# A change to a kernel

A Trainium2 kernel in raw Bass. Each change is traced through the code before it is run; then its result is given, and at the end why.

## The inputs

From the reference program:

~~~python
kernel_name = 'mk_prb_d1_jaxref_r8_455eb1'
~~~

The reference program's inputs, by name, type and shape:

~~~text
L0_attn_hidden_states: float32 [1, 1024, 512]
L0_attn_in_proj_w: float32 [18560, 512]
L0_attn_conv_w: float32 [10240, 1, 4]
L0_attn_conv_b: float32 [10240]
L0_attn_dt_bias: float32 [128]
L0_attn_A_log: float32 [128]
L0_attn_D: float32 [128]
L0_attn_norm_w: float32 [8192]
L0_attn_out_proj_w: float32 [512, 8192]
L0_ffn_c1_w: float32 [16, 512]
L0_ffn_c2_w: float32 [1792, 16]
L0_ffn_w1: float32 [1792, 512]
L0_ffn_w2t: float32 [1792, 512]
~~~

## The kernel

This version passes the check below. Parts that the changes do not touch are left out, as marked.

~~~python
from contextlib import ExitStack
import concourse.bass as bass
from concourse import mybir
F32 = mybir.dt.float32
BF16 = mybir.dt.bfloat16
F32R = mybir.dt.float32r
ALU = mybir.AluOpType
ACT = mybir.ActivationFunctionType
AX = mybir.AxisListType
P = 128
L = 1024
HID = 512
KT = HID // P
NH = 128
HD = 64
DIN = NH * HD
G = 8
N = 128
CW = 4
HG = NH // G
GC = HG * HD
XT = GC // P
WT = XT + 2
HALVES = 2
TH = L // HALVES
CH = TH // P
NT = L // P
# ... lines 28 to 31 left out
RANK = 16
FT = INTER // P
# ... lines 34 to 39 stand in the diff
SLOTS = CH + 2
TURN_TILES = [([], [])] * (SLOTS - 1) + [([], list(range(WT)))]
TURN_LOADS = [[]] * (SLOTS - 1) + [list(range(AHEAD, WT + AHEAD))]
def bc(ap, axis, shape):
    return ap.unsqueeze(axis).broadcast_to(shape)
def build(nc, hidden, wz, wx, wdt, cw, cb, dt_bias, a_log, d_skip, norm_w, wout, c1, c2, w1, w2, out):
    sets = ExitStack()
    with sets:
        def sb(ctx, name, shape, dt=F32):
            return ctx.enter_context(nc.sbuf_tensor(name, shape, dt))
        def pb(ctx, name, shape, dt=F32):
# ... lines 51 to 59 stand in the diff
        halo_dram = nc.dram_tensor("halo_scratch", [G, P, WT * (CW - 1)], F32, kind="Internal").ap()
        acc = sb(sets, "acc", [P, CH, HID])
        xnp = sb(sets, "xnp", [P, 2, KT, TH], F32R)
        ident = sb(sets, "ident", [P, P])
        upper = sb(sets, "upper", [P, 2, P])
        epsc = sb(sets, "epsc", [P, 1])
        wxs = sb(sets, "wxs", [P, 2, KT, P])
# ... lines 67 to 77 stand in the diff
        xnz = sb(ctx, "xnz", [P, KT, TH])
        xn1 = sb(ctx, "xn1", [P, KT, TH])
# ... lines 80 to 96 left out
        v = sb(ctx, "v", [P, NT, NH])
        av = sb(ctx, "av", [P, NT, NH])
        dt = sb(ctx, "dt", [P, NT, NH])
        cs = sb(ctx, "cs", [P, NT, NH])
# ... lines 101 to 107 stand in the diff
        s_late = sem("p_late")
        s_const = sem("p_const")
# ... lines 110 to 121 left out
        s_csT = sem("p_csT")
# ... lines 123 to 130 left out
        s_htc = sem("p_htc")
        s_o = sem("p_o")
# ... lines 133 to 138 stand in the diff
        def normed(t):
            return (xnz if t < CH else xn1)[:, :, (t % CH) * P:(t % CH + 1) * P]
        block = ctx.enter_context(nc.Block())
        @block.sync
        def _(sp):
# ... lines 144 to 146 left out
            sp.dma_start(dtb[:], bc(dt_bias, 0, [P, NH])).then_inc(s_w["dt"], 16)
            sp.dma_start(aneg[:], bc(a_log, 0, [P, NH])).then_inc(s_w["dt"], 16)
# ... lines 149 to 153 left out
            for t in range(2):
                sp.dma_start(wxs[:, t], wx[t]).then_inc(d_wx[t], 16)
# ... lines 156 to 173 stand in the diff
            pool.memset(ident[:], 0.0).then_inc(s_pool, 1)
            pool.memset(upper[:], 1.0).then_inc(s_pool, 1)
            pool.memset(epsc[:], EPS).then_inc(s_const, 1)
            pool.wait_ge(s_pool, 2)
            pool.affine_select(out=ident[:], in_=ident[:], compare_op=ALU.not_equal, fill=1.0, base=0,
                               pattern=[[-1, P]], channel_multiplier=1).then_inc(s_const, 1)
            pool.affine_select(out=upper[:, 0, :], in_=upper[:, 0, :], compare_op=ALU.is_ge, fill=0.0, base=0,
                               pattern=[[1, P]], channel_multiplier=-1).then_inc(s_const, 1)
            pool.iota(ramp[:], pattern=[[-1, BLK]], base=BLK, channel_multiplier=0,
# ... lines 183 to 188 stand in the diff
            act.wait_ge(s_bn, 2 * NT)
            act.activation(rstd[:], mv[:, :, 1], ACT.Sqrt, bias=epsc[:, 0:1]).then_inc(s_std, 1)
            for t in range(NT):
                act.wait_ge(s_xt, t + 1)
                act.activation(normed(t),
                               banks[t % 2][:, 0:HID].rearrange("p (k c) -> p k c", k=KT),
                               ACT.Copy).then_inc(s_xnT, 1)
            act.activation(xnp[:, 0], xnz[:], ACT.Copy).then_inc(s_part, 1)
            act.wait_ge(s_w["dt"], 48)
            act.activation(aneg[:], aneg[:], ACT.Exp).then_inc(s_dact, 1)
# ... lines 199 to 202 left out
            for half in range(2):
                act.wait_ge(s_r, half + 1)
                act.activation(tT[:, half * 512:(half + 1) * 512], banks[3][0:RANK, half * 512:(half + 1) * 512],
                               ACT.Copy).then_inc(s_rc, 1)
            for half in range(HALVES):
                act.wait_ge(s_csm, NT + half + 1)
                act.activation(csT[:, half * CH:(half + 1) * CH, :],
                               banks[1][:, half * 512:(half + 1) * 512].rearrange("p (t c) -> p t c", t=CH),
                               ACT.Copy).then_inc(s_csT, 1)
            def tables(half):
# ... lines 213 to 219 stand in the diff
                                   ACT.Exp).then_inc(s_tab, 1)
            tables(0)
            for t in range(NT):
# ... lines 223 to 232 left out
        def _(dve):
# ... lines 234 to 277 left out
            for t in range(NT):
                dve.wait_ge(s_csm, t + 1)
                dve.tensor_copy(cs[:, t, :], banks[t % 2][:, 0:P]).then_inc(s_cs, 1)
                dve.tensor_copy(tot[:, t, :], banks[t % 2][:, P:2 * P]).then_inc(s_cs, 1)
                dve.wait_ge(s_cs, 3 * t + 2)
                dve.tensor_tensor(av[:, t, :], tot[:, t, :], cs[:, t, :], ALU.subtract).then_inc(s_cs, 1)
            dve.wait_ge(s_cs, 3 * NT)
            dve.tensor_scalar(av[:], av[:], 0.0, None, ALU.min).then_inc(s_cs, 1)
            def tables(half):
# ... lines 287 to 297 stand in the diff
            for t in range(NT):
                inter = [banks[b][:].rearrange("p (a c) -> p a c", a=2)[:, :, 0:FN] for b in range(2)]
# ... lines 300 to 334 left out
        def _(pe):
# ... lines 336 to 394 left out
            for t in range(NT):
# ... lines 396 to 403 left out
                for n, b in enumerate((1, 0)):
                    pe.wait_ge(s_htc, 2 * t + n + 1)
                    if t + 1 < NT:
                        gate(t + 1, b)
                    pe.wait_ge(s_w["w2b" if b else "w2a"], 16)
                    for f in range(7 * b, 7 * b + 7):
                        last = pe.matmul(banks[2][:, 0:HID], hmT[:, f, :], w2s[:, f, :],
# ... lines 411 to 417 stand in the diff
        stage = sb(ctx, "stage", [P, GC])
# ... lines 419 to 421 left out
        raw = sb(ctx, "raw", [P, 2, CW - 1 + TH])
        conv = sb(ctx, "conv", [P, 2, TH])
        cws = sb(ctx, "cws", [P, 2, WT, CW])
# ... lines 425 to 433 stand in the diff
        xdt = sb(ctx, "xdt", [P, GC])
# ... lines 435 to 439 left out
        gb = sb(ctx, "gb", [P, 2, 2, P])
# ... lines 441 to 443 left out
        d_tab = [sem(f"d_tab{p}") for p in range(2)]
# ... lines 445 to 447 left out
        d_cs = [sem(f"d_cs{b}") for b in range(2)]
# ... lines 449 to 451 left out
        w_hi, w_lo = sem("w_hi"), sem("w_lo")
        d_out, d_acc_in = sem("d_out"), sem("d_acc_in")
        tile_mm, tile_raw, tile_tap, tile_conv, tile_silu = (
            sem(x) for x in ("tile_mm", "tile_raw", "tile_tap", "tile_conv", "tile_silu"))
        conv_step = sem("conv_step")
        g_mm, z_mm, xt_mm, yd_mm, st_mm, yo_mm, yt_mm, o_mm = (
# ... lines 458 to 465 stand in the diff
        passed = sem("passed")
        tileb = banks[0]
        zb, xb, yb = banks[1], banks[2], banks[3]
        def done(count, k):
            return count + (k + 1 + CREDIT)
# ... lines 471 to 474 left out
        def units(eng, body, first_tiles):
            if first_tiles:
                for t in range(WT):
                    first_tiles(t)
            for half in range(HALVES):
                with eng.Fori(0, G // 2 - 1) as i:
                    for p in range(2):
                        body(half, i, p, half)
                for p in range(2):
                    body(half, G // 2 - 1, p, half if p == 0 else half + 1)
        def counts(eng, half, i, p):
            pair = i + half * (G // 2)
            if not isinstance(pair, int):
                pair = eng.snap(pair)
            u = pair * 2 + p
            return pair, u, pair * (2 * CH) + p * CH, pair * (2 * WT) + (p + 1) * WT
        block = ctx.enter_context(nc.Block())
        def group_of_next(half, i, p):
            g = i * 2 + p + 1
            return g % G if isinstance(g, int) else g
# ... lines 495 to 500 stand in the diff
                if isinstance(row, int):
                    row %= G * WT
                sp.wait_ge(w_lo, done(w0, t - 2))
                sp.dma_start(wxs[:, w % 2], wx[row]).then_inc(d_wx[w % 2], 16)
            def load_conv(g, par, nhalf, w0):
                sp.wait_ge(tile_conv, done(w0, -1))
                sp.dma_start(cws[:, par], cw[g]).then_inc(d_cw[par], 16)
                sp.dma_start(cbs[:, par], cb[g]).then_inc(d_cw[par], 16)
                if nhalf == 1:
# ... lines 510 to 523 stand in the diff
                sp.dma_start(stage[:], wz[g, :, k]).then_inc(d_wz, 16)
            def leave(half, q0, c):
# ... lines 526 to 528 left out
                if half == 0:
                    sp.wait_ge(d_out, 16 * (c + 1))
                    sp.dma_start(acc[:, c, :], rest_dram[:, c * HID:(c + 1) * HID]).then_inc(d_acc_in, 16)
# ... lines 532 to 539 stand in the diff
                    load_gate(0, 0, t - (WT - 2))
            def body(half, i, p, nhalf):
                pair, u, q0, w0 = counts(sp, half, i, p)
                g = i * 2 + p
                ng = group_of_next(half, i, p)
# ... lines 545 to 551 stand in the diff
                        sp.dma_start(wos[:], wout[g]).then_inc(d_wo, 16)
                        sp.dma_start(nws[:], norm_w[g]).then_inc(d_wo, 16)
                        if half == 1:
                            sp.wait_ge(st_up, done(q0, -1))
                            sp.dma_start(state[:, 0], state_dram[g]).then_inc(d_state_in, 16)
                    if s == 0 and half == 0:
                        sp.wait_ge(tile_tap, done(w0, -1))
                        sp.dma_start(halo_dram[g], halo[:, p].rearrange("p t c -> p (t c)")).then_inc(d_halo_out, 16)
                    if s == 1:
# ... lines 561 to 565 left out
                        elif after < HALVES * G:
                            load_conv(after % G, p, after // G, w0)
                    if s == 2 and more:
                        sp.wait_ge(o_acc, done(q0, -1))
# ... lines 570 to 577 stand in the diff
                        pieces = {CH: (0, 1), CH + 1: (2, 3)}
# ... lines 579 to 593 left out
                    if s == CH + 1 and half == 0:
                        sp.wait_ge(st_up, done(q0, CH - 1))
                        sp.dma_start(state_dram[g], state[:, 0]).then_inc(d_state_out, 16)
                    if s > CH - 2 and isinstance(g, int) and g == G - 1:
                        leave(half, q0, s - (CH - 1))
                if isinstance(g, int) and g == G - 1:
                    leave(half, q0, CH - 1)
            units(sp, body, None)
            sp.wait_ge(d_out, 16 * NT)
            sp.wait_ge(d_state_out, 16 * (G + 1))
# ... lines 604 to 611 stand in the diff
                pe.wait_ge(tile_raw, done(w0, t - 2))
                for k in range(KT):
                    for a, b in ((0, 0), (0, 1), (1, 0)):
                        last = pe.matmul(tileb[:, (w % 2) * 512:(w % 2) * 512 + TH], wxp[:, w % 2, a, k, :],
# ... lines 616 to 622 stand in the diff
                    if nhalf < HALVES:
                        for t in ts:
                            project(w0, 1 - p, t)
                tiles, loads = plan(half, nhalf)
                for s in range(SLOTS):
                    if s < CH:
# ... lines 629 to 636 stand in the diff
                        project_next(tiles[s][0])
                    if s >= 2:
# ... lines 639 to 641 left out
                        pe.wait_ge(x_tok, done(q0, min(s - 1, CH - 1)))
                        for k in range(XT):
                            last = pe.transpose(xb[:, k * P:(k + 1) * P], y[:, k * P:(k + 1) * P], ident[:])
                        last.then_inc(yt_mm, 1)
# ... lines 646 to 669 left out
                    if 1 <= s <= CH:
# ... lines 671 to 685 left out
                        if c == 0:
                            if half == 0:
                                pe.wait_ge(st_zero, u + 1)
                            else:
                                pe.wait_ge(d_state_in, (u + (1 - G)) * 16)
                        else:
                            pe.wait_ge(st_up, done(q0, c - 1))
                        if s == 1:
                            pe.wait_ge(z_gate, done(q0, 0))
                        else:
                            pe.wait_ge(o_acc, done(q0, s - 2))
                        for b in range(2):
# ... lines 698 to 703 stand in the diff
                        else:
                            pe.wait_ge(yT_cp, done(q0, -1))
                            pe.wait_ge(tile_silu, done(w0, -1))
                        for k in range(XT):
# ... lines 708 to 713 stand in the diff
                        else:
                            pe.wait_ge(o_acc, done(q0, -1))
                            pe.wait_ge(wz_lo, (u + 1) * KT)
                        for b in range(2):
                            for k in range(KT):
                                for m, x in ((0, 0), (0, 1), (1, 0)):
                                    last = pe.matmul(zb[:, b * 512:(b + 1) * 512], xnp[:, m, k, tok],
# ... lines 721 to 730 stand in the diff
                w = par * WT + t
                act.wait_ge(tile_mm, done(w0, t))
                act.wait_ge(tile_conv, done(w0, t - 2))
                act.wait_ge(tile_tap, done(w0, t - 2))
                act.activation(raw[:, w % 2, CW - 1:], tileb[:, (w % 2) * 512:(w % 2) * 512 + TH],
                               ACT.Copy).then_inc(tile_raw, 1)
            def split(pair, w0, par, t):
                w = par * WT + t
                act.wait_ge(d_wx[w % 2], (pair * WT + (w // 2 + 1)) * 16)
                act.wait_ge(tile_mm, done(w0, t - 2))
                act.activation(wxp[:, w % 2, 0], wxs[:, w % 2], ACT.Copy).then_inc(w_hi, 1)
            def silu_tile(w0, q0, par, t):
                w = par * WT + t
                act.wait_ge(tile_conv, done(w0, t))
                if q0 is not None:
                    act.wait_ge(yo_mm, done(q0, -1))
                act.activation(xT[par][:, t, :], conv[:, w % 2, :], ACT.Silu).then_inc(tile_silu, 1)
            def split_gate(n, z0, k):
                act.wait_ge(d_wz, (n + (k + 1)) * 16)
# ... lines 750 to 758 stand in the diff
                    split(0, 0, 0, 1)
                copy_raw(0, 0, t)
                split(0, 0, 0, t + 2)
                if t:
                    silu_tile(0, None, 0, t - 1)
                if t >= WT - KT:
# ... lines 765 to 771 stand in the diff
                more = nhalf < HALVES
                turn = nhalf == 1 and half == 0
                tiles, loads = plan(half, nhalf)
                for s in range(SLOTS):
                    if more and s <= CH:
# ... lines 777 to 792 left out
                    if more and s >= CH:
                        if turn and s == CH:
                            act.wait_ge(z_mm, done(q0, CH - 1))
                            for n in range(2):
                                act.wait_ge(d_stage, 16 * (n + 1))
                                act.activation(xnp[:, 0, 2 * n:2 * n + 2].rearrange("p k t -> p (k t)"), stage[:],
                                               ACT.Copy).then_inc(xn_hi, 1)
                        if s == CH:
                            split_gate((u + 1) * KT, q0, 0)
# ... lines 802 to 808 stand in the diff
                        act.wait_ge(o_acc, done(q0, c - 4))
                        act.wait_ge(x_lo, done(q0, min(s - 1, CH - 1)))
                        act.activation(xdt[:], y[:], ACT.Square, accum_out=ssq[:, c:c + 1]).then_inc(y_sq, 1)
                        act.wait_ge(y_sq, done(q0, c))
                        act.activation(rn[:, c:c + 1], ssq[:, c:c + 1], ACT.Ln, scale=1.0 / GC,
                                       bias=epsc[:, 0:1]).then_inc(rn_step, 1)
                        act.wait_ge(rn_step, q0 + (c + 1))
# ... lines 816 to 828 stand in the diff
                        act.wait_ge(y_sum, done(q0, s - 2))
                        act.activation(xtok[:, s % 2], xb[:], ACT.Copy).then_inc(x_tok, 1)
                    if more and s == CH:
                        split_gate((u + 1) * KT, q0, 1)
                    if more:
                        for t in tiles[s][1]:
                            copy_raw(w0, 1 - p, t)
                            if splits(half, i, p, t):
# ... lines 837 to 844 stand in the diff
                    if s < CH:
                        act.wait_ge(z_mm, done(q0, s))
                        act.wait_ge(y_gate, done(q0, s - 1))
                        act.activation(gates[:], zb[:], ACT.Silu).then_inc(z_gate, 1)
# ... lines 849 to 858 stand in the diff
                w = par * WT + t
                if t == 0:
                    pool.wait_ge(d_cw[par], (pair + 1) * 32)
                    if half == 1:
                        pool.wait_ge(d_halo_in[par], (pair + (1 - G // 2)) * 16)
                pool.wait_ge(tile_raw, done(w0, t))
                pool.wait_ge(tile_silu, done(w0, t - 2))
# ... lines 866 to 868 left out
                else:
                    pool.tensor_copy(raw[:, w % 2, 0:CW - 1], halo[:, par, t, :])
                pool.tensor_scalar(conv[:, w % 2], raw[:, w % 2, CW - 1:], cws[:, par, t, CW - 1:CW],
                                   cbs[:, par, t:t + 1], ALU.mult, ALU.add).then_inc(tile_tap, 1)
            def split(w0, par, t):
# ... lines 874 to 892 stand in the diff
                more = nhalf < HALVES
                tiles, loads = plan(half, nhalf)
                for s in range(SLOTS):
                    if more:
                        for t in tiles[s][0]:
# ... lines 898 to 908 stand in the diff
                        pool.wait_ge(y_dg, done(q0, c))
                        pool.tensor_tensor(y[:], y[:], xtok[:, c % 2], ALU.add).then_inc(y_sum, 1)
                    if more:
# ... lines 912 to 915 left out
                    if s < CH:
                        pool.wait_ge(x_tok, done(q0, s))
# ... lines 918 to 931 left out
                    if s == 1:
                        pool.wait_ge(d_wo, (u + 1) * 32)
                        ready(pool)
                        for k in range(XT):
                            last = pool.tensor_scalar(wos[:, k, :], wos[:, k, :], nws[:, k:k + 1], 1.0,
                                                      ALU.mult, ALU.mult)
                        last.then_inc(wo_norm, 1)
            units(pool, body, first)
# ... lines 940 to 946 stand in the diff
                dve.wait_ge(tile_tap, done(w0, t))
                for k in range(CW - 1):
                    if k:
                        dve.wait_ge(conv_step, w0 * 2 + (2 * t + k))
                    last = dve.scalar_tensor_tensor(out=conv[:, w % 2], in0=raw[:, w % 2, k:k + TH],
                                                    scalar=cws[:, par, t, k:k + 1], in1=conv[:, w % 2],
                                                    op0=ALU.mult, op1=ALU.add)
                    last.then_inc(conv_step if k < CW - 2 else tile_conv, 1)
# ... lines 955 to 963 stand in the diff
                if half == HALVES - 1 and c == CH - 1:
# ... lines 965 to 968 left out
                dve.wait_ge(yo_mm, done(q0, c))
                dve.wait_ge(yt_mm, done(q0, c - 1))
                dve.wait_ge(y_sq, done(q0, c - 1))
# ... lines 972 to 974 left out
            def add_out(q0, half, c):
                if half == 1:
                    dve.wait_ge(d_acc_in, 16 * (c + 1))
                dve.wait_ge(o_mm, done(q0, c))
                dve.wait_ge(y_rn, done(q0, c))
                dve.wait_ge(o_acc, done(q0, c - 1))
                dve.scalar_tensor_tensor(out=acc[:, c, :], in0=zb[:, 0:HID], scalar=rn[:, c:c + 1],
                                         in1=acc[:, c, :], op0=ALU.mult, op1=ALU.add).then_inc(o_acc, 1)
            def first(t):
# ... lines 984 to 991 stand in the diff
                turn = nhalf == 1 and half == 0
                tiles, loads = plan(half, nhalf)
# ... lines 994 to 1000 stand in the diff
                                          upper[:].rearrange("p a c -> p (a c)"), ALU.mult).then_inc(g_cp, 1)
# ... lines 1002 to 1009 stand in the diff
                            dve.wait_ge(st_zero, u + 1)
                        if c == 0 and half == 1:
                            dve.wait_ge(d_state_in, (u + (1 - G)) * 16)
                        dve.wait_ge(st_up, done(q0, c - 1))
                        dve.wait_ge(yo_mm, done(q0, c - 1))
# ... lines 1015 to 1025 left out
                    if 1 <= s <= CH:
                        c = s - 1
                        dve.wait_ge(yd_mm, done(q0, c))
                        dve.wait_ge(x_d, done(q0, c))
                        dve.tensor_tensor(xtok[:, c % 2], yb[:], xtok[:, c % 2], ALU.add).then_inc(y_dg, 1)
                    if s == 1:
                        take_state(q0, half, p, 0)
                    if more and s == 1:
                        for t in tiles[s][0]:
# ... lines 1035 to 1045 stand in the diff
                                dve.wait_ge(xn_hi, n + 1)
                                dve.tensor_tensor(xnp[:, 1, 2 * n:2 * n + 2].rearrange("p k t -> p (k t)"), stage[:],
                                                  xnp[:, 0, 2 * n:2 * n + 2].rearrange("p k t -> p (k t)"),
                                                  ALU.subtract).then_inc(xn_lo, 1)
# ... lines 1050 to 1115 left out
~~~

## The check

Each version is built for the chip and then run in the instruction-level simulator with its race detector on. The run must end, and the outputs must be finite and agree with the reference within bounds. A version can fail by a data race, a semaphore race, a deadlock, NaN or inf, wrong values, a read of memory that it has not written, or a refusal by the build. The simulator fills memory that was never written with NaN and refuses most reads of bytes that still belong to an earlier tile.

## Change 1, to the kernel above

~~~diff
--- before.py
+++ after.py
@@ -34,6 +34,9 @@
 FN = INTER // 4
 TABS = 4
 CREDIT = 4
+PARTS = 3
+TAB = 16 * (2 + PARTS)
+SEG = PARTS * HG
 TILES = [([0], [1]), ([2], [3]), ([4], []), ([], [5]), ([], [6, 7]), ([8], [9])]
 LOADS = [[4, 5], [6, 7], [8], [9], [10, 11], [12, 13]]
 AHEAD = 4
@@ -51,9 +54,8 @@
             return ctx.enter_context(nc.psum_tensor(name, shape, dt))
         def sem(name):
             return sets.enter_context(nc.semaphore(name))
-        cs_dram = nc.dram_tensor("cs_scratch", [NT, NH, P], F32, kind="Internal").ap()
+        cs_dram = nc.dram_tensor("cs_scratch", [PARTS, NH, L], BF16, kind="Internal").ap()
         tab_dram = nc.dram_tensor("tab_scratch", [HALVES, G, P, TABS * CH * HG], F32, kind="Internal").ap()
-        cst_dram = nc.dram_tensor("csj_scratch", [HALVES, G, P, CH * HG], F32, kind="Internal").ap()
         state_dram = nc.dram_tensor("state_scratch", [G, P, GC], F32, kind="Internal").ap()
         xn_dram = nc.dram_tensor("xn_scratch", [2, P, 2 * TH], F32, kind="Internal").ap()
         rest_dram = nc.dram_tensor("rest_scratch", [P, CH * HID], F32, kind="Internal").ap()
@@ -67,11 +69,11 @@
         d_wx = [sem(f"d_wx{b}") for b in range(2)]
         banks = [pb(sets, f"bank{i}", [P, 1024]) for i in range(4)]
         prologue(nc, sb, sem, banks, xn_dram, xnp, acc, ident, upper, epsc, hidden, wdt, dt_bias, a_log, c1, c2, w1, w2,
-                 cs_dram, tab_dram, cst_dram, rest_dram, wx, wxs, d_wx)
+                 cs_dram, tab_dram, rest_dram, wx, wxs, d_wx)
         scan(nc, sb, sem, banks, wxs, d_wx, xn_dram, xnp, acc, ident, upper, epsc, wz, wx, cw, cb, d_skip, norm_w, wout,
-             cs_dram, tab_dram, cst_dram, rest_dram, state_dram, halo_dram, out)
+             cs_dram, tab_dram, rest_dram, state_dram, halo_dram, out)
 def prologue(nc, sb, sem, banks, xn_dram, xnp, acc, ident, upper, epsc, hidden, wdt, dt_bias, a_log, c1, c2, w1, w2,
-             cs_dram, tab_dram, cst_dram, rest_dram, wx, wxs, d_wx):
+             cs_dram, tab_dram, rest_dram, wx, wxs, d_wx):
     TT = G * HG
     with ExitStack() as ctx:
         rest = sb(ctx, "rest", [P, CH, HID])
@@ -101,7 +103,7 @@
         tot = sb(ctx, "tot", [P, NT, NH])
         csT = sb(ctx, "csT", [P, NT, P])
         tabs = sb(ctx, "tabs", [P, G, TABS, CH, HG])
-        csj = sb(ctx, "csj", [P, G, CH, HG])
+        csb = sb(ctx, "csb", [P, PARTS, L], BF16)
         s_hid = [sem(f"p_hid{t}") for t in range(NT)]
         s_w = {k: sem(f"p_w_{k}") for k in ("w1", "w2a", "w2b", "c", "dt")}
         s_spill = sem("p_spill")
@@ -133,6 +135,7 @@
         s_add = sem("p_add")
         s_pool = sem("p_pool")
         s_part = sem("p_part")
+        s_seg = sem("p_seg")
         high = banks[2]
         def residual(t):
             return acc[:, t, :] if t < CH else rest[:, t - CH, :]
@@ -156,18 +159,16 @@
             sp.wait_ge(s_xnT, NT)
             sp.dma_start(xn_dram.rearrange("a p f -> p a f"), xn1[:].rearrange("p (a k) t -> p a (k t)", a=2)
                          ).then_inc(s_late, 16)
-            sp.wait_ge(s_csT, 2)
-            sp.dma_start(cs_dram.rearrange("t h p -> h t p"), csT[:]).then_inc(s_spill, 16)
+            sp.wait_ge(s_seg, 2 * PARTS - 1)
+            sp.dma_start(cs_dram.rearrange("m h t -> h m t"), csb[:]).then_inc(s_spill, 16)
             for half in range(HALVES):
                 sp.wait_ge(s_tab, 5 * (half + 1))
                 sp.dma_start(tab_dram[half].rearrange("g p f -> p g f"),
                              tabs[:].rearrange("p g a c h -> p g (a c h)")).then_inc(s_spill, 16)
-                sp.dma_start(cst_dram[half].rearrange("g p f -> p g f"),
-                             csj[:].rearrange("p g c h -> p g (c h)")).then_inc(s_spill, 16)
-                sp.wait_ge(s_spill, 16 * (1 + 2 * (half + 1)))
+                sp.wait_ge(s_spill, 16 * (1 + (half + 1)))
             sp.wait_ge(s_add, NT)
             sp.dma_start(rest_dram, rest[:].rearrange("p c n -> p (c n)")).then_inc(s_spill, 16)
-            sp.wait_ge(s_spill, 16 * (2 + 2 * HALVES))
+            sp.wait_ge(s_spill, 16 * (2 + HALVES))
             sp.wait_ge(s_late, 16)
         @block.gpsimd
         def _(pool):
@@ -183,6 +184,15 @@
                       allow_small_or_imprecise_dtypes=True).then_inc(s_const, 1)
             pool.wait_ge(s_part, 1)
             pool.tensor_tensor(xnp[:, 1], xnz[:], xnp[:, 0], ALU.subtract).then_inc(s_part, 1)
+            pool.wait_ge(s_csT, 2)
+            flat = csT[:].rearrange("p t c -> p (t c)")
+            for m in range(PARTS):
+                if m:
+                    pool.wait_ge(s_seg, 2 * m)
+                pool.tensor_copy(csb[:, m], flat).then_inc(s_seg, 1)
+                if m < PARTS - 1:
+                    pool.wait_ge(s_seg, 2 * m + 1)
+                    pool.tensor_tensor(flat, flat, csb[:, m], ALU.subtract).then_inc(s_seg, 1)
         @block.scalar
         def _(act):
             act.wait_ge(s_const, 4)
@@ -213,7 +223,7 @@
                 c0, c1_ = half * CH, (half + 1) * CH
                 act.wait_ge(s_cs, 3 * NT + 1)
                 if half:
-                    act.wait_ge(s_spill, 16 * (1 + 2 * half))
+                    act.wait_ge(s_spill, 16 * (1 + half))
                 for k, src in ((1, cs), (2, av), (3, tot)):
                     act.activation(tabs[:, :, k].rearrange("p g c h -> p c g h"),
                                    src[:, c0:c1_, :].rearrange("p c (g h) -> p c g h", g=G),
@@ -287,11 +297,10 @@
                 c0, c1_ = half * CH, (half + 1) * CH
                 dt_half = dt[:, c0:c1_, :].rearrange("p c (g h) -> p c g h", g=G)
                 if half:
-                    dve.wait_ge(s_spill, 16 * (1 + 2 * half))
+                    dve.wait_ge(s_spill, 16 * (1 + half))
                 dve.wait_ge(s_tab, 5 * half + 3)
                 for c in range(CH):
                     dve.tensor_copy(tabs[:, :, 0, c, :], dt_half[:, c])
-                    dve.tensor_copy(csj[:, :, c, :], cs[:, c0 + c, :].rearrange("p (g h) -> p g h", g=G))
                     last = dve.tensor_tensor(tabs[:, :, 2, c, :], tabs[:, :, 2, c, :], dt_half[:, c], ALU.mult)
                 last.then_inc(s_tab, 2)
             dve.wait_ge(s_const, 4)
@@ -411,7 +420,7 @@
                                          start=f == 7, stop=f == 6)
                 last.then_inc(s_o, 1)
 def scan(nc, sb, sem, banks, wxs, d_wx, xn_dram, xnp, acc, ident, upper, epsc, wz, wx, cw, cb, d_skip, norm_w, wout,
-         cs_dram, tab_dram, cst_dram, rest_dram, state_dram, halo_dram, out):
+         cs_dram, tab_dram, rest_dram, state_dram, halo_dram, out):
     with ExitStack() as ctx:
         xT = [sb(ctx, f"xT{p}", [P, WT, TH]) for p in range(2)]
         wxp = sb(ctx, "wxp", [P, 2, 2, KT, P], F32R)
@@ -425,9 +434,10 @@
         cbs = sb(ctx, "cbs", [P, 2, WT])
         halo = sb(ctx, "halo", [P, 2, WT, CW - 1])
         tab = sb(ctx, "tab", [P, 2, TABS, CH, HG])
-        csj = sb(ctx, "csj2", [P, 2, CH, HG])
+        segl = sb(ctx, "segl", [SEG + PARTS, 2, TH], BF16)
+        segr = sb(ctx, "segr", [SEG + PARTS, HG, P], BF16)
         dsk = sb(ctx, "dsk", [P, 2, HG])
-        M = [sb(ctx, f"M{b}", [P, HG, P]) for b in range(2)]
+        M = sb(ctx, "M", [P, HG, P])
         state = sb(ctx, "state", [P, 2, GC])
         xtok = sb(ctx, "xtok", [P, 2, GC])
         Mp = sb(ctx, "Mp", [P, 2, HG, P], BF16)
@@ -458,8 +468,9 @@
             sem(x) for x in ("g_mm", "z_mm", "xt_mm", "yd_mm", "st_mm", "yo_mm", "yt_mm", "o_mm"))
         z_gate, x_tok, m_exp, y_sq, y_rn, yT_cp, rn_step = (
             sem(x) for x in ("z_gate", "x_tok", "m_exp", "y_sq", "y_rn", "yT_cp", "rn_step"))
-        m_sub, x_dec, x_d, y_sum = (sem(x) for x in ("m_sub", "x_dec", "x_d", "y_sum"))
-        m_hi, m_min, m_lo, x_hi, x_lo = (sem(x) for x in ("m_hi", "m_min", "m_lo", "x_hi", "x_lo"))
+        x_dec, x_d, y_sum = (sem(x) for x in ("x_dec", "x_d", "y_sum"))
+        m_hi, m_lo, x_hi, x_lo = (sem(x) for x in ("m_hi", "m_lo", "x_hi", "x_lo"))
+        seg_a, seg_b, m_exp_a, seg_one = (sem(x) for x in ("seg_a", "seg_b", "m_exp_a", "seg_one"))
         g_cp, x_dt, m_mul, st_dec, st_up, y_off, y_dg, y_gate, o_acc = (
             sem(x) for x in ("g_cp", "x_dt", "m_mul", "st_dec", "st_up", "y_off", "y_dg", "y_gate", "o_acc"))
         st_zero, wo_norm, halo_zero = sem("st_zero"), sem("wo_norm"), sem("halo_zero")
@@ -495,6 +506,7 @@
         @block.sync
         def _(sp):
             sp.sem_inc(d_state_out, 16)
+            sp.wait_ge(seg_one, 2 + PARTS)
             def load_tile(w0, par, g, t):
                 w = par * WT + t
                 row = g * WT + t
@@ -510,14 +522,14 @@
                     sp.dma_start(halo[:, par].rearrange("p t c -> p (t c)"), halo_dram[g]).then_inc(d_halo_in[par], 16)
             def load_tab(g, par, half):
                 sp.dma_start(tab[:, par].rearrange("p a c h -> p (a c h)"), tab_dram[half, g]).then_inc(d_tab[par], 16)
-                sp.dma_start(csj[:, par].rearrange("p c h -> p (c h)"), cst_dram[half, g]).then_inc(d_tab[par], 16)
+                for m in range(PARTS):
+                    sp.dma_start(segl[m * HG:(m + 1) * HG, par],
+                                 cs_dram[m, bass.ds(g * HG, HG), half * TH:(half + 1) * TH]).then_inc(d_tab[par], 16)
                 sp.dma_start(dsk[:, par], bc(d_skip[g], 0, [P, HG])).then_inc(d_tab[par], 16)
             def load_cs(q0, half, g, c):
-                sp.wait_ge(m_lo, done(q0, c - 2))
-                sp.wait_ge(m_hi, done(q0, c - 2))
-                sp.dma_start(M[c % 2][:],
-                             cs_dram[half * CH + c, bass.ds(g * HG, HG), :].unsqueeze(0).broadcast_to([P, HG, P])
-                             ).then_inc(d_cs[c % 2], 16)
+                sp.wait_ge(seg_b, done(q0, c - 1))
+                t0 = (half * CH + c) * P
+                sp.dma_start(segr[SEG:], cs_dram[:, bass.ds(g * HG, HG), t0:t0 + P]).then_inc(d_cs[c % 2], 16)
             def load_gate(n, g, k):
                 if k or not isinstance(n, int):
                     sp.wait_ge(wz_lo, n + k)
@@ -532,8 +544,7 @@
             load_conv(0, 0, 0, 0)
             load_conv(1, 1, 0, 0)
             load_tab(0, 0, 0)
-            for c in range(2):
-                load_cs(0, 0, 0, c)
+            load_cs(0, 0, 0, 0)
             for t in range(2, WT + AHEAD):
                 load_tile(0, 0, 0, t)
                 if WT - 2 <= t < WT - 2 + KT:
@@ -545,7 +556,7 @@
                 more = nhalf < HALVES
                 tiles, loads = plan(half, nhalf)
                 for s in range(SLOTS):
-                    if 1 <= s < CH - 1:
+                    if s < CH - 1:
                         load_cs(q0, half, g, s + 1)
                     if s == 0:
                         sp.wait_ge(o_mm, done(q0, -1))
@@ -570,8 +581,6 @@
                         load_tab(ng, 1 - p, nhalf)
                     if s == CH - 1 and more:
                         load_cs(q0 + CH, nhalf, ng, 0)
-                    if s == CH and more:
-                        load_cs(q0 + CH, nhalf, ng, 1)
                     turn = more and nhalf != half
                     pieces = {CH - 1: (0,), CH: (1, 2), CH + 1: (3,)}
                     if turn:
@@ -604,8 +613,28 @@
             sp.wait_ge(d_halo_out, 16 * G)
         @block.tensor
         def _(pe):
-            for s in (tile_mm, g_mm, z_mm, xt_mm, yd_mm, st_mm, yo_mm, yt_mm, o_mm):
+            for s in (tile_mm, g_mm, z_mm, xt_mm, yd_mm, st_mm, yo_mm, yt_mm, o_mm, seg_a, seg_b):
                 pe.sem_inc(s, CREDIT)
+            def segment(q0, par, c, n):
+                for b in range(2):
+                    head = n * (HG // 2) + b * (HG // 4)
+                    last = pe.matmul(yb[:, b * 512:(b + 1) * 512], segl[:, par, c * P:(c + 1) * P],
+                                     segr[:, head:head + HG // 4, :].rearrange("p h t -> p (h t)"),
+                                     start=True, stop=True)
+                last.then_inc(seg_b if n else seg_a, 1)
+            def segment_a(u, pair, q0, par, c):
+                if c == 0:
+                    pe.wait_ge(d_tab[par], (pair + 1) * TAB)
+                pe.wait_ge(d_cs[c % 2], (u * (CH // 2) + (c // 2 + 1)) * 16)
+                segment(q0, par, c, 0)
+            def segment_b(q0, par, c):
+                pe.wait_ge(m_exp_a, done(q0, c))
+                segment(q0, par, c, 1)
+            def first(t):
+                project(0, 0, t)
+                if t == WT - 1:
+                    segment_a(0, 0, 0, 0, 0)
+                    segment_b(0, 0, 0)
             def project(w0, par, t):
                 w = par * WT + t
                 pe.wait_ge(w_lo, done(w0, t))
@@ -616,7 +645,8 @@
                                          xnp[:, b, k, :], start=k == 0 and a + b == 0, stop=k == KT - 1 and a == 1)
                 last.then_inc(tile_mm, 1)
             def body(half, i, p, nhalf):
-                _, u, q0, w0 = counts(pe, half, i, p)
+                pair, u, q0, w0 = counts(pe, half, i, p)
+                npair = pair if p == 0 else pair + 1
                 def project_next(ts):
                     if nhalf == 1 and half == 0 and ts:
                         pe.wait_ge(xn_lo, 2)
@@ -629,8 +659,7 @@
                         tok = slice(s * P, (s + 1) * P)
                         if s == 0:
                             pe.wait_ge(tile_silu, done(w0, 1 - WT))
-                        pe.wait_ge(y_dg, done(q0, max(s - 2, -1)))
-                        pe.wait_ge(g_cp, done(q0, s - 1))
+                        pe.wait_ge(m_exp, done(q0, s))
                         pe.matmul(yb[:, 0:P], xT[p][:, 0, tok], xT[p][:, 1, tok], start=True, stop=True)
                         pe.transpose(yb[:, P:2 * P], xT[p][:, 0, tok], ident[:]).then_inc(g_mm, 1)
                     if s <= CH:
@@ -698,6 +727,16 @@
                             last = pe.matmul(zb[:, b * 512:(b + 1) * 512], xT[p][:, 1, before],
                                              state[:, c % 2, b * 512:(b + 1) * 512], start=True, stop=True)
                         last.then_inc(yo_mm, 1)
+                    ahead = s < CH - 1 or (s == CH and nhalf < HALVES)
+                    if ahead:
+                        if s:
+                            pe.wait_ge(y_dg, done(q0, s - 1))
+                        else:
+                            pe.wait_ge(g_cp, done(q0, 0))
+                        if s < CH - 1:
+                            segment_a(u, pair, q0, p, s + 1)
+                        else:
+                            segment_a(u + 1, npair, q0 + CH, 1 - p, 0)
                     if s < CH:
                         if s:
                             pe.wait_ge(st_up, done(q0, s - 1))
@@ -708,6 +747,11 @@
                             last = pe.transpose(xb[:, k * P:(k + 1) * P], xT[p][:, 2 + k, tok], ident[:])
                         last.then_inc(xt_mm, 1)
                     project_next(tiles[s][1])
+                    if ahead:
+                        if s < CH - 1:
+                            segment_b(q0, p, s + 1)
+                        else:
+                            segment_b(q0 + CH, 1 - p, 0)
                     if s < CH:
                         if s:
                             pe.wait_ge(y_off, done(q0, s - 1))
@@ -721,10 +765,10 @@
                                                      wzp[:, x, k, b * 512:(b + 1) * 512],
                                                      start=k == 0 and m + x == 0, stop=k == KT - 1 and m == 1)
                         last.then_inc(z_mm, 1)
-            units(pe, body, lambda t: project(0, 0, t))
+            units(pe, body, first)
         @block.scalar
         def _(act):
-            for s in (tile_raw, tile_silu, z_gate, x_tok, m_exp, y_sq, y_rn, yT_cp, m_hi, w_hi):
+            for s in (tile_raw, tile_silu, z_gate, x_tok, m_exp_a, m_exp, y_sq, y_rn, yT_cp, m_hi, w_hi):
                 act.sem_inc(s, CREDIT)
             act.wait_ge(halo_zero, 1)
             def copy_raw(w0, par, t):
@@ -750,9 +794,13 @@
                 if k == 0 and z0 is not None:
                     act.wait_ge(z_mm, done(z0, CH - 1))
                 act.activation(wzp[:, 0, k], stage[:], ACT.Copy).then_inc(wz_hi, 1)
-            def decay(q0, c):
-                act.wait_ge(m_min, done(q0, c))
-                act.activation(M[c % 2][:], M[c % 2][:], ACT.Exp).then_inc(m_exp, 1)
+            def decay_a(q0, c):
+                act.wait_ge(seg_a, done(q0, c))
+                act.wait_ge(m_lo, done(q0, c - 1))
+                act.activation(M[:, 0:HG // 2].rearrange("p h t -> p (h t)"), yb[:], ACT.Exp).then_inc(m_exp_a, 1)
+            def decay_b(q0, c):
+                act.wait_ge(seg_b, done(q0, c))
+                act.activation(M[:, HG // 2:].rearrange("p h t -> p (h t)"), yb[:], ACT.Exp).then_inc(m_exp, 1)
             def first(t):
                 if t == 0:
                     split(0, 0, 0, 0)
@@ -765,7 +813,8 @@
                     split_gate(0, None, t - (WT - KT))
                 if t == WT - 1:
                     silu_tile(0, None, 0, t)
-                    decay(0, 0)
+                    decay_a(0, 0)
+                    decay_b(0, 0)
             def body(half, i, p, nhalf):
                 pair, u, q0, w0 = counts(act, half, i, p)
                 npair = pair if p == 0 else pair + 1
@@ -802,7 +851,7 @@
                     if s < CH:
                         act.wait_ge(m_mul, done(q0, s))
                         act.wait_ge(yd_mm, done(q0, s - 1))
-                        act.activation(Mp[:, 0], M[s % 2][:], ACT.Copy).then_inc(m_hi, 1)
+                        act.activation(Mp[:, 0], M[:], ACT.Copy).then_inc(m_hi, 1)
                     if s >= 2:
                         c = s - 2
                         act.wait_ge(y_gate, done(q0, c))
@@ -816,13 +865,13 @@
                         act.activation(rn[:, c:c + 1], rn[:, c:c + 1], ACT.Exp, scale=-0.5).then_inc(y_rn, 1)
                     if more and s > CH:
                         split_gate((u + 1) * KT, q0, 3)
-                    if s == CH - 2:
-                        decay(q0, s + 1)
-                    elif s == CH and more:
-                        decay(q0 + CH, 0)
                     if more:
                         for t in (tiles[s - 1][1] if s else []) + tiles[s][0]:
                             silu_tile(w0, q0, 1 - p, t)
+                    if s < CH - 1:
+                        decay_a(q0, s + 1)
+                    elif s == CH and more:
+                        decay_a(q0 + CH, 0)
                     if s < CH:
                         act.wait_ge(xt_mm, done(q0, s))
                         act.wait_ge(y_dg, done(q0, s - 2))
@@ -837,8 +886,10 @@
                                 split(npair, w0, 1 - p, t + 2)
                             if turn and t:
                                 silu_tile(w0, q0, 1 - p, t - 1)
-                    if s < CH - 2:
-                        decay(q0, s + 1)
+                    if s < CH - 1:
+                        decay_b(q0, s + 1)
+                    elif s == CH and more:
+                        decay_b(q0 + CH, 0)
                     if more and s == SLOTS - 1:
                         for t in tiles[s][1][-1:]:
                             silu_tile(w0, q0, 1 - p, t)
@@ -849,10 +900,18 @@
             units(act, body, first)
         @block.gpsimd
         def _(pool):
-            for s in (w_lo, tile_tap, m_sub, x_dec, x_d, y_sum):
+            for s in (w_lo, tile_tap, x_dec, x_d, y_sum):
                 pool.sem_inc(s, CREDIT)
             pool.memset(raw[:], 0.0).then_inc(halo_zero, 1)
+            pool.memset(segl[:], 1.0).then_inc(seg_one, 1)
+            pool.memset(segr[:], 0.0).then_inc(seg_one, 1)
             pool.wait_ge(halo_zero, 1)
+            pool.wait_ge(seg_one, 2)
+            for m in range(PARTS):
+                if m:
+                    pool.wait_ge(seg_one, 2 + m)
+                pool.affine_select(out=segr[:], in_=segr[:], compare_op=ALU.not_equal, fill=-1.0, base=-m * HG,
+                                   pattern=[[-1, HG], [0, P]], channel_multiplier=1).then_inc(seg_one, 1)
             def ready(eng):
                 eng.sem_inc(passed, 1)
             def tap(pair, w0, par, half, t):
@@ -874,19 +933,12 @@
                 w = par * WT + t
                 pool.wait_ge(w_hi, done(w0, t))
                 pool.tensor_tensor(wxp[:, w % 2, 1], wxs[:, w % 2], wxp[:, w % 2, 0], ALU.subtract).then_inc(w_lo, 1)
-            def subtract(u, q0, par, c):
-                pool.wait_ge(d_cs[c % 2], (u * (CH // 2) + (c // 2 + 1)) * 16)
-                pool.tensor_tensor(M[c % 2][:], M[c % 2][:], bc(csj[:, par, c], 2, [P, HG, P]),
-                                   ALU.subtract).then_inc(m_sub, 1)
             def first(t):
                 if t == 0:
                     split(0, 0, 0)
                     split(0, 0, 1)
                 tap(0, 0, 0, 0, t)
                 split(0, 0, t + 2)
-                if t == WT - 1:
-                    pool.wait_ge(d_tab[0], 48)
-                    subtract(0, 0, 0, 0)
             def body(half, i, p, nhalf):
                 pair, u, q0, w0 = counts(pool, half, i, p)
                 npair = pair if p == 0 else pair + 1
@@ -898,11 +950,6 @@
                             tap(npair, w0, 1 - p, nhalf, t)
                             if splits(half, i, p, t):
                                 split(w0, 1 - p, t + 2)
-                    if s < CH - 1:
-                        subtract(u, q0, p, s + 1)
-                    elif s == CH and more:
-                        pool.wait_ge(d_tab[1 - p], (npair + 1) * 48)
-                        subtract(u + 1, q0 + CH, 1 - p, 0)
                     if 1 <= s <= CH:
                         c = s - 1
                         pool.wait_ge(y_off, done(q0, c))
@@ -940,7 +987,7 @@
         @block.vector
         def _(dve):
             for s in (tile_conv, g_cp, x_dt, m_mul, st_up, y_off, y_dg, y_gate, o_acc,
-                      m_min, m_lo, x_hi, x_lo):
+                      m_lo, x_hi, x_lo):
                 dve.sem_inc(s, CREDIT)
             def convolve(w0, par, t):
                 w = par * WT + t
@@ -955,9 +1002,6 @@
             def split_gate(n, k):
                 dve.wait_ge(wz_hi, n + (k + 1))
                 dve.tensor_tensor(wzp[:, 1, k], stage[:], wzp[:, 0, k], ALU.subtract).then_inc(wz_lo, 1)
-            def bound(q0, c):
-                dve.wait_ge(m_sub, done(q0, c))
-                dve.tensor_scalar(M[c % 2][:], M[c % 2][:], 0.0, None, ALU.min).then_inc(m_min, 1)
             def take_state(q0, half, p, c):
                 dve.wait_ge(st_mm, done(q0, c))
                 dve.wait_ge(st_dec, q0 + (c + 1))
@@ -984,8 +1028,6 @@
                 convolve(0, 0, t)
                 if t >= WT - KT:
                     split_gate(0, t - (WT - KT))
-                if t == WT - 1:
-                    bound(0, 0)
             def body(half, i, p, nhalf):
                 pair, u, q0, w0 = counts(dve, half, i, p)
                 more = nhalf < HALVES
@@ -994,7 +1036,7 @@
                 for s in range(SLOTS):
                     if s < CH:
                         if s == 0:
-                            dve.wait_ge(d_tab[p], (pair + 1) * 48)
+                            dve.wait_ge(d_tab[p], (pair + 1) * TAB)
                         dve.wait_ge(g_mm, done(q0, s))
                         dve.wait_ge(st_mm, done(q0, s - 2))
                         dve.tensor_tensor(gb[:, s % 2].rearrange("p a c -> p (a c)"), yb[:, 0:2 * P],
@@ -1002,8 +1044,9 @@
                     if s < CH:
                         dve.wait_ge(m_exp, done(q0, s))
                         dve.wait_ge(g_cp, done(q0, s))
-                        dve.tensor_tensor(M[s % 2][:], M[s % 2][:], bc(gb[:, s % 2, 0, :], 1, [P, HG, P]),
-                                          ALU.mult).then_inc(m_mul, 1)
+                        dve.scalar_tensor_tensor(out=M[:], in0=M[:], scalar=1.0,
+                                                 in1=bc(gb[:, s % 2, 0, :], 1, [P, HG, P]),
+                                                 op0=ALU.min, op1=ALU.mult).then_inc(m_mul, 1)
                     if 1 <= s <= CH:
                         c = s - 1
                         if c == 0 and half == 0:
@@ -1035,11 +1078,7 @@
                             convolve(w0, 1 - p, t)
                     if s < CH:
                         dve.wait_ge(m_hi, done(q0, s))
-                        dve.tensor_tensor(Mp[:, 1], M[s % 2][:], Mp[:, 0], ALU.subtract).then_inc(m_lo, 1)
-                    if s < CH - 1:
-                        bound(q0, s + 1)
-                    elif s == CH and more:
-                        bound(q0 + CH, 0)
+                        dve.tensor_tensor(Mp[:, 1], M[:], Mp[:, 0], ALU.subtract).then_inc(m_lo, 1)
                     if more and s >= CH:
                         if turn and s == CH:
                             for n in range(2):
~~~

### Trace

1. Inventory, in diff order.
- Constants: PARTS=3, TAB=80, SEG=48.
- DRAM: cs_dram becomes [3, NH, L] BF16; cst_dram goes.
- Prologue: csj is replaced by csb [P,3,L] BF16. s_seg is new, the SP spill waits are recounted, and Pool makes a three-part split of csT.
- Scan buffers: segl and segr (51 partitions, BF16) arrive, and M shrinks to one buffer.
- SP: load_tab issues five DMAs; load_cs writes segr[48:51] and waits seg_b.
- PE: segment matmuls go to yb (banks[3]); the waits of g_mm change.
- ACT: decay_a and decay_b read yb and write M.
- Pool: segr is initialised; subtract and the d_tab waits go.
- DVE: bound goes; the min moves into the multiply by gb.

2. Prologue split. m=0: copy (1), wait 1, subtract (2). m=1: wait 2, copy (3), wait 3, subtract (4). m=2: wait 4, copy (5). SP waits 2*3-1=5. Pool starts at s_csT 2, which ACT raises before tables, so no cycle forms. Three BF16 pieces carry about 24 bits of cs.

3. s_spill. The cs DMA gives 16 and tab half 0 gives 32, the value SP waits for at half 0 and ACT and DVE wait for at half 1 (16*(1+1)). Tab half 1 gives 48 and rest 64; the last wait is 16*(2+2)=64. Every wait asks for the full sum of DMAs issued so far, so partial completions cannot satisfy it.

4. Shapes and meaning. segr is 0 with -1 where p = 16m + h, for m=0,1,2. Rows 48..50 are hit by no m and receive cs pieces [3,16,128]. segl rows 0..47 are pieces [16,512] three times; rows 48..50 stay 1.0. The product at (i, h, t) is cs[h,t] - cs[h,i], the sign of the old M minus csj. Heads n*8+b*4 for four heads make 512 columns, one bank each: n=0 covers heads 0-7, n=1 covers 8-15. BF16 operands start at partition 0, output is FP32 PSUM, and each DMA keeps its dtype. All are legal.

5. First reads of segl and segr. seg_one reaches 2 after the memsets, then 3, 4, 5. SP waits 5 before any load, and PE waits d_tab and d_cs, so it is behind both the memsets and the DMAs. Pool waits between dependent selects too.

6. Counts. load_tab: 1+3+1 DMAs = 80 = TAB. PE waits (pair+1)*80 and npair at the crossing; DVE the same. d_cs: unit 0 c=0 waits 16 on sem 0, c=1 16 on sem 1, c=2 32, c=3 32; unit 1 c=0 waits 48. Loads are one c=0 before the loop, c=1..3 at slots 0..2, next c=0 at slot 3: these match. load_cs(0) waits seg_b done(0,-1)=4, PE's credit. ACT credits m_exp_a.

7. Single segr buffer: load_cs(c) waits seg_b of c-1, whose matmuls are its last readers. For segl, the visible wait before the slot-2 load is o_acc done(q0,-1), behind the previous unit's o_mm and so its segments. Both are closed.

8. Does yb overlap? Slot 0: g_mm(0), g_cp(0), then seg_a(1) after g_cp(0). ACT reads it; seg_b(1) waits m_exp_a(1). g_mm(1) waits m_exp(1). Slot 1: yd_mm(0), y_dg(0), then seg_a(2) after y_dg(0), which DVE issues after g_cp(1). Slot 3 has no segment; slot 4 places the next unit's seg_a after y_dg(3), and next g_mm(0) waits m_exp. The removed waits on y_dg(s-2) and g_cp(s-1) are thus implied through seg_a. The yd_mm waits are left out and unchanged. No bank conflict follows from the printed lines.

9. Single M. decay_a(s+1) waits m_lo(s), after DVE's subtract and after m_hi. decay_b follows on the same queue. m_exp is raised by decay_b only; is the first half covered for DVE? decay_b waits seg_b, which waited m_exp_a, so it is.

10. Deadlock, slot 0: m_exp(0) exists from first; DVE m_mul(0), ACT m_hi(0), DVE m_lo(0). PE seg_a(1) needs g_cp(0) and d_cs[1], the first load of SP's slot. ACT decay_a(1), x_tok(0), copy_raw(1), then decay_b(1) after PE's project(1) and seg_b(1). A cycle would need DVE to wait x_tok(0) before m_lo(0); no printed line there does. Middle slot 2: y_dg(1) precedes m_lo(2) in DVE and needs yd_mm(1), issued before seg_a(3); x_d(1) is from Pool's slot 1. SP waits seg_b(2) from PE slot 1. Last slot pair: slot 4 decay_a(next) needs m_lo(3) from slot 3 and seg_a(next) after y_dg(3); PE projects 6 and 7 before seg_b, ACT copies both before decay_b. At the turn, the projections sit in slot 5 and do not enter. The last unit has no next segment. No cycle appears.

11. Pool loses its own d_tab wait. Its printed work begins behind x_tok(0), which ACT raises after m_hi(0), which waits m_mul(0), which DVE issues after its d_tab wait. That covers tab and dsk reads placed after the x_tok wait; the other lines are left out.

12. Exp before min. For t < i the difference is positive, and with a large decay exp may overflow to inf. min(inf, 1.0) is 1, and the masked gb entry is 0, so the product is 0 and no NaN arises. For t >= i values are at most about 1. Whether an inf inside M occurs depends on the inputs, which are left out; the outputs stay finite.

13. Space: scan drops 8 KiB + 512 B and adds 2 + 4 KiB. The prologue gains 6 - 2 = 4 KiB; its total cannot be formed, while the visible buffers are near 90 KiB of about 208.

14. Weighing: the riskiest new access is seg_a writing yb while DVE could still read it, closed by `pe.wait_ge(y_dg, done(q0, s - 1))` and the g_cp wait in slot 0. Left as doubts are an intermediate inf in M and the unseen Pool and DVE lines. The forecast is a pass.

Verdict before the run: it passes the check (chance of passing: 72 in 100).

### Result

The version produced NaN or inf.

~~~text
NonfiniteError: dt.float32@bank3_set:[[1024, 128], [1, 1024]]_acted has 1622 nonfinite elements, 1.23748779296875%
~~~

## Trying a fix

Step 12 found the overflow but judged it harmless. bank3_set is `yb`, and "_acted" marks its activation output; the 1622 nonfinite elements are 1.2375 percent of 128 by 1024. The bound must precede `ACT.Exp`, in `decay_a` and `decay_b` alike; ScalarE can supply it without another engine's handshake.

~~~diff
--- before.py
+++ after.py
@@ -472,4 +472,5 @@
         m_hi, m_lo, x_hi, x_lo = (sem(x) for x in ("m_hi", "m_lo", "x_hi", "x_lo"))
         seg_a, seg_b, m_exp_a, seg_one = (sem(x) for x in ("seg_a", "seg_b", "m_exp_a", "seg_one"))
+        m_neg = sem("m_neg")
         g_cp, x_dt, m_mul, st_dec, st_up, y_off, y_dg, y_gate, o_acc = (
             sem(x) for x in ("g_cp", "x_dt", "m_mul", "st_dec", "st_up", "y_off", "y_dg", "y_gate", "o_acc"))
@@ -769,5 +770,5 @@
         @block.scalar
         def _(act):
-            for s in (tile_raw, tile_silu, z_gate, x_tok, m_exp_a, m_exp, y_sq, y_rn, yT_cp, m_hi, w_hi):
+            for s in (tile_raw, tile_silu, z_gate, x_tok, m_exp_a, m_neg, m_exp, y_sq, y_rn, yT_cp, m_hi, w_hi):
                 act.sem_inc(s, CREDIT)
             act.wait_ge(halo_zero, 1)
@@ -798,8 +799,13 @@
                 act.wait_ge(seg_a, done(q0, c))
                 act.wait_ge(m_lo, done(q0, c - 1))
-                act.activation(M[:, 0:HG // 2].rearrange("p h t -> p (h t)"), yb[:], ACT.Exp).then_inc(m_exp_a, 1)
+                act.activation(M[:, 0:HG // 2].rearrange("p h t -> p (h t)"), yb[:], ACT.Relu,
+                               scale=-1.0).then_inc(m_exp_a, 1)
             def decay_b(q0, c):
                 act.wait_ge(seg_b, done(q0, c))
-                act.activation(M[:, HG // 2:].rearrange("p h t -> p (h t)"), yb[:], ACT.Exp).then_inc(m_exp, 1)
+                act.activation(M[:, HG // 2:].rearrange("p h t -> p (h t)"), yb[:], ACT.Relu,
+                               scale=-1.0).then_inc(m_neg, 1)
+                act.wait_ge(m_exp_a, done(q0, c))
+                act.wait_ge(m_neg, done(q0, c))
+                act.activation(M[:], M[:], ACT.Exp, scale=-1.0).then_inc(m_exp, 1)
             def first(t):
                 if t == 0:
~~~

Relu of the negated difference followed by Exp of its negative is exp(min(x, 0)), at most 1. `m_exp_a` still frees `yb` for `seg_b`, and `m_exp` follows the whole exponential. `m_neg` gets one credit set and one increment per chunk, so its count matches `done`. No buffer is added. The remaining risk is a race in left-out lines that the early stop hid. Chance of passing: 80 in 100.

The patched version passed the check.

The run confirms that bounding Exp's input ends the nonfinite result; it does not show whether the added wait on `m_exp_a` is needed, and the patched version was not run on a chip. The patch cures the fault. It gives up exponentiating the first half before `seg_b`, and leaves `op0=ALU.min` with nothing to clamp. A VectorE `min` from `yb` into `M` before Exp would be another place.

## Why change 1 failed

The check fails a version by "NaN or inf", and the message shows that it applies this to an activation's own result. By the signs in step 12, the elements that can overflow are those masked later; the message does not name them. Before the change, `bound` applied `min` with 0.0 and `decay` waited for `m_min`, so no exponent was positive. By the code's arithmetic a chip would not be harmed: min(inf, 1.0) is 1 and the masked `gb` is 0. That was not run.

The trace in hindsight. Step 12 went wrong. It found the exact place, "exp may overflow to inf", and then closed it with "the outputs stay finite". Step 14 carried it only as a doubt and forecast a pass, which the run refuted. Step 11's "Its printed work begins behind x_tok(0)" is too wide, since the taps and splits for `tiles[0][0]` stand before that wait; its conclusion speaks only of reads after the wait and is not touched. The assumption was that only outputs count, although the check's "NaN or inf" is not limited to them. The arithmetic after Exp in step 12 fits the code, but it answers a different question.

The printed diff held the warning: it deletes `dve.tensor_scalar(M[c % 2][:], M[c % 2][:], 0.0, None, ALU.min)` and puts a min only after `m_exp`. The input magnitudes are not printed, so inf was possible from the code, not certain. The patched version showed no second fault and leaves these counts of steps 3 and 6 as they were: 80 for `TAB`, `d_cs` 16, 32 and 48, `s_spill` 64.

To carry over. When a change moves a clamp from before an Exp to after it, check whether the Exp can overflow on any element computed, including those masked later, and bound its input where it can, because this checker rejects an inf in the activation's own result.
